# A change to a kernel

A Trainium2 kernel in raw Bass for eight cores. Each change is traced through the code before it is run; then its result is given, and at the end why.

## The inputs

From the reference program:

~~~python
kernel_name = 'mk_seq_postln_d1_jaxref_1024_51e3da'
def setup_inputs(seed: int = 0):
    np.random.seed(seed)
    _w = jnp.asarray
    def _L0_attn_setup():
        import jax, jax.numpy as jnp
        import numpy as np
        from jax import lax
        BATCH, LENGTH, D_MODEL = (2, 2048, 1024)
        D_STATE, D_CONV, D_INNER = (16, 4, 2048)
        key = jax.random.key(seed)
        ks = jax.random.split(key, 9)
        s = 0.02
        return {'x': jax.random.normal(ks[0], (BATCH, LENGTH, D_MODEL), jnp.float32), 'W_in': jax.random.normal(ks[1], (D_MODEL, 2 * D_INNER), jnp.float32) * s, 'conv_w': jax.random.normal(ks[2], (D_INNER, 1, D_CONV), jnp.float32) * s, 'conv_b': jax.random.normal(ks[3], (D_INNER,), jnp.float32) * s, 'W_xproj': jax.random.normal(ks[4], (D_INNER, 2 * D_STATE), jnp.float32) * s, 'W_dt': jax.random.normal(ks[5], (D_INNER, D_INNER), jnp.float32) * s, 'b_dt': jax.random.normal(ks[6], (D_INNER,), jnp.float32) * s, 'A_log': jnp.log(jnp.arange(1, D_STATE + 1, dtype=jnp.float32)), 'D_param': jnp.ones((D_INNER,), jnp.float32), 'W_out': jax.random.normal(ks[7], (D_INNER, D_MODEL), jnp.float32) * s}
    _L0_attn_in = _L0_attn_setup()
    def _L0_ffn_setup():
        import jax, jax.numpy as jnp
        import numpy as np
        TOP_K = 2
        key = jax.random.key(seed)
        ks = jax.random.split(key, 8)
        B, S, D = (2, 2048, 1024)
        N_r, N_s = (16, 2)
        u = jax.random.normal(ks[0], (B, S, D), dtype=jnp.float32)
        centroids = jax.random.normal(ks[1], (N_r, D), dtype=jnp.float32)
        expert_biases = jnp.zeros((N_r,), dtype=jnp.float32)
        Wr = jax.random.normal(ks[2], (N_r, D, D), dtype=jnp.float32) * (1.0 / np.sqrt(D))
        br = jax.random.normal(ks[3], (N_r, D), dtype=jnp.float32) * 0.01
        Ws = jax.random.normal(ks[4], (N_s, D, D), dtype=jnp.float32) * (1.0 / np.sqrt(D))
        bs = jax.random.normal(ks[5], (N_s, D), dtype=jnp.float32) * 0.01
        return {'u': u, 'centroids': centroids, 'expert_biases': expert_biases, 'Wr': Wr, 'br': br, 'Ws': Ws, 'bs': bs}
    _L0_ffn_in = _L0_ffn_setup()
    _d = {
        "L0_attn_x": _L0_attn_in["x"],
        "L0_attn_W_in": _L0_attn_in["W_in"],
        "L0_attn_conv_w": _L0_attn_in["conv_w"],
        "L0_attn_conv_b": _L0_attn_in["conv_b"],
        "L0_attn_W_xproj": _L0_attn_in["W_xproj"],
        "L0_attn_W_dt": _L0_attn_in["W_dt"],
        "L0_attn_b_dt": _L0_attn_in["b_dt"],
        "L0_attn_A_log": _L0_attn_in["A_log"],
        "L0_attn_D_param": _L0_attn_in["D_param"],
        "L0_attn_W_out": _L0_attn_in["W_out"],
        "L0_ffn_centroids": _L0_ffn_in["centroids"],
        "L0_ffn_expert_biases": _L0_ffn_in["expert_biases"],
        "L0_ffn_Wr": _L0_ffn_in["Wr"],
        "L0_ffn_br": _L0_ffn_in["br"],
        "L0_ffn_Ws": _L0_ffn_in["Ws"],
        "L0_ffn_bs": _L0_ffn_in["bs"],
    }
    _x0 = _d["L0_attn_x"]
    _d["L0_attn_x"] = jax.random.normal(jax.random.fold_in(jax.random.key(seed), 1), (4, 4096, 1024), dtype=_x0.dtype)
    del _x0
    return _d
~~~

## The kernel

This version passes the check below. Parts that the changes do not touch are left out, as marked.

~~~python
import contextlib
import numpy as np
import concourse.bass as bass
import concourse.mybir as mybir
from concourse.bass_utils import run_bass_kernel_spmd
F32 = mybir.dt.float32
BF16 = mybir.dt.bfloat16
I32 = mybir.dt.int32
ALU = mybir.AluOpType
AF = mybir.ActivationFunctionType
AX = mybir.AxisListType
D = 1024
C2 = 2048
NST = 16
TV = 4096
TA = 256
NCH = TV // TA
UW = 2 * TA
NU = 128
CT = C2 // 128
DT = D // 128
NEXP = 16
EPS = 1e-5
SPLIT = 11
NTX = 2 * SPLIT
NJX = 2 * NTX * 128 // 256
NBX = (2 * NTX * 128 + 16 * 255) // 256
NX = 3
NCV = 2
NDT = 2
RD = 10
RU = 12
RB = 4
RY = 6
RS = 3
RG = 3
LAG = 3
POOL_N = (2, 5, 8, 11, 14)
def tasks_at(nk, pk, k, u):
    out = []
    t = k + 1
    if t < nk:
        if u < 64 and u % 8 == 1:
            out.append(("xi", t, u // 8, 2))
        if u < 64 and u % 8 == 5:
            out.append(("cv", t, u // 8, 2))
        if u == 66:
            out.append(("bc", t, 0, 2))
        if k >= 0 and u >= 72 and (u - 72) % 7 == 0:
            out.append(("dt", t, (u - 72) // 7, 1))
    if k == 0 and u % 16 == 8 and u < 112:
        out.append(("dt", 0, u // 16 + 1, 2))
    if t < nk:
        if k >= 0 and u >= 69 and (u - 69) % 7 == 0 and u < 125:
            out.append(("dt", t, (u - 69) // 7, 0))
        if k < 0 and u == 69:
            out.append(("dt", t, 0, 2))
        if t >= pk and u == 124:
            out.append(("rs", t, 0, 2))
    if k >= pk and u in (10, 26, 42, 58, 74, 89, 109):
        out.append(("rs", k, (10, 26, 42, 58, 74, 89, 109).index(u) + 1, 2))
    return out
class Plan:
    def __init__(self, nk, pk):
        self.nk, self.pk = nk, pk
        self.use, self.step, self.slot = {}, {}, {}
        self.seq = {"x": [], "cv": [], "dt": []}
        self.at = []
        for g in range((nk + 1) * NU):
            ts = tasks_at(nk, pk, g // NU - 1, g % NU)
            self.at.append(ts)
            for kind, k, p, part in ts:
                key = (kind, k, p)
                if key not in self.use:
                    self.use[key] = len(self.use)
                    r = {"xi": "x", "rs": "x", "cv": "cv", "dt": "dt"}.get(kind)
                    if r:
                        self.slot[key] = len(self.seq[r])
                        self.seq[r].append(key)
                self.step[key] = g
        self.n = nk * NU
        self.r0 = pk * NU
        self.cd, self.cp = [], []
        d = q = 0
        for i in range(self.n):
            self.cd.append(d)
            self.cp.append(q)
            if i >= self.r0:
                if i % NST in POOL_N:
                    q += 1
                else:
                    d += 1
        self.nd, self.np = d, q
        self.hslot, self.hprev, held = [], [], {}
        for i in range(self.n):
            b = i % 5 if i < self.r0 else 3 + self.cp[i] % 2 if i % NST in POOL_N else self.cd[i] % 3
            self.hslot.append(b)
            self.hprev.append(held.get(b))
            held[b] = i
def build_nc():
# ... lines 101 to 103 left out
    dm = lambda n, s, t, k="ExternalInput": nc.dram_tensor(n, s, t, kind=k).ap()
# ... lines 105 to 136 left out
    PP = es.enter_context(nc.psum_tensor("PP", [128, 4096], F32))
    pb = [PP[:, i * 512:(i + 1) * 512] for i in range(8)]
    S = lambda n: es.enter_context(nc.semaphore(n))
# ... lines 140 to 160 left out
    s_mm = S("s_mm")
    s_ev = S("s_ev")
    s_halo = S("s_halo")
    s_u = S("s_u")
    s_xib = S("s_xib")
    s_e = S("s_e")
    s_d = S("s_d")
    s_sr = S("s_sr")
    s_dA = S("s_dA")
    s_keep = S("s_keep")
    s_ln = S("s_ln")
    s_first = S("s_first")
    s_fp = S("s_fp")
    s_put = S("s_put")
    s_b0 = [S(f"s_b0{i}") for i in range(2)]
    s_dbu = S("s_dbu")
    s_scan = S("s_scan")
    s_du = S("s_du")
# ... lines 179 to 229 left out
    def program(R, pl):
        esF = contextlib.ExitStack()
        NK, PK = pl.nk, pl.pk
        NN, R0 = pl.n, pl.r0
        USE, SLOT, STEP = pl.use, pl.slot, pl.step
        NPAIR = 8 * (NK - PK)
        NTT = 2 * (NK - PK)
        TCAP = NTT * 128
        NBLK = (2 * TCAP + 16 * 255) // 256
        NJ = 2 * TCAP // 256
        ids_hbm = ids_hbm_x[0:NEXP * TCAP // 2]
        sid128 = es.enter_context(nc.sbuf_tensor(f"sid128{R}", [128, 128], F32))
        sf = lambda n, s, t: esF.enter_context(nc.sbuf_tensor(n + R, s, t))
        colt = sf("colt", [128, 3 * CT + NST], F32)
        negA = sf("negA", [128, NST], F32)
# ... lines 245 to 251 left out
        xib = [sf(f"xib{i}", [128, CT * TA], BF16) for i in range(2)]
        u_b = [sf(f"u{i}", [128, UW], F32) for i in range(RU)]
        d_b = [sf(f"d{i}", [128, UW], F32) for i in range(RD)]
        du = [sf(f"du{i}", [128, UW], F32) for i in range(2)]
        dBu = [sf(f"dBu{i}", [128, UW], F32) for i in range(RB)]
        ym = [sf(f"ym{i}", [128, UW], F32) for i in range(RY)]
        hS = [sf(f"hS{i}", [128, UW], F32) for i in range(2)]
        sres = [sf(f"sres{i}", [128, UW], F32) for i in range(RS)]
        g_b = [sf(f"g{i}", [128, UW], BF16) for i in range(RG)]
        bcl = [sf(f"bcl{i}", [128, UW], F32) for i in range(NST)]
        b0 = [sf(f"b0{i}", [128, NST], F32) for i in range(2)]
        e0 = sf("e0", [128, RD * 2 * NST], F32)
        fpart = sf("fpart", [128, 4 * NST], F32)
        first = [sf(f"first{i}", [128, 2 * NST], F32) for i in range(2)]
        bcst = [sf(f"bcst{i}", [32, TA], F32) for i in range(2)]
        carry = sf("carry", [128, 2 * NU], F32)
# ... lines 268 to 272 left out
        half = lambda ap: ap.rearrange("p (c t) -> p c t", t=TA)
        rest = lambda ap: half(ap)[:, :, 1:TA]
        pairs = lambda ap: ap.rearrange("p (n c) -> p n c", c=2)
        decay = pb[0:2]
        hP = pb[2:5]
        yP = pb[5]
        dense = pb[6:8]
        def h_at(i):
            b = pl.hslot[i]
            return hP[b] if b < 3 else hS[b - 3][:]
        def ym_wait(e, i):
            if i % NST in POOL_N:
                e.wait_ge(s_ymp, pl.cp[i] + 1)
            else:
                e.wait_ge(s_ymd, pl.cd[i] + 1)
        def pool_front(ge):
            cast = lambda dst, src, sem: ge.dma_start(out=dst, in_=src).then_inc(sem, 16)
# ... lines 290 to 307 left out
            def make_dbu(i):
                q, n = i // NST, i % NST
                if n == 0:
                    ge.wait_ge(s_du, q + 1)
                ge.wait_ge(s_bc[n], 16 * (i // NU + 1))
                if i >= RB:
                    ge.wait_ge(s_scan, i - RB + 1)
                ge.tensor_tensor(rest(dBu[i % RB][:]), rest(du[q % 2][:]),
                                 bcl[n][:, 1:TA].rearrange("p (o t) -> p o t", o=1).broadcast_to([128, 2, TA - 1]),
                                 ALU.mult).then_inc(s_dbu, 1)
            def make_ym(i):
                ge.wait_ge(s_scan, i + 1)
                if i - R0 >= RY:
                    ge.wait_ge(s_ya, i - R0 - RY + 1)
                ge.tensor_tensor(half(ym[i % RY][:]), half(h_at(i)),
                                 bcl[i % NST][:, TA:].rearrange("p (o t) -> p o t", o=1).broadcast_to([128, 2, TA]),
                                 ALU.mult).then_inc(s_ymp, 1)
            make_dbu(0)
            make_dbu(1)
            for i in range(NN):
                if i + 2 < NN:
                    make_dbu(i + 2)
                j = i - 2
                if j >= R0 and j % NST in POOL_N:
                    make_ym(j)
# ... lines 333 to 343 left out
        def sp_front(sy):
            act = [[] for _ in range((NK + 1) * NU + NU)]
            sy.dma_start(out=sid128[:], in_=id128f).then_inc(s_const, 16)
            sy.dma_start(out=colt[:], in_=cols).then_inc(s_const, 16)
            def load_x(k):
# ... lines 349 to 370 left out
            def load_wcv(j):
                kind, k, p = pl.seq["cv"][j]
                if j >= NCV:
                    sy.wait_ge(s_mm, USE[pl.seq["cv"][j - NCV]] + 1)
                if k == 0:
                    sy.wait_ge(c_cv[p // 4], 16)
                sy.dma_start(out=wcv[j % NCV][:], in_=cv_bf[p]).then_inc(s_wcv[j % NCV], 16)
            def load_wdt(j):
                kind, k, p = pl.seq["dt"][j]
                if j >= NDT:
                    sy.wait_ge(s_mm, USE[pl.seq["dt"][j - NDT]] + 1)
                if k == 0:
                    sy.wait_ge(c_dt[p // 2], 16)
                sy.dma_start(out=wdt[j % NDT][:], in_=Wd_bf[p]).then_inc(s_wdt[j % NDT], 16)
            def store_bc(k):
                sy.wait_ge(s_ev, USE[("bc", k, 0)] + 1)
                sy.dma_start(out=bc_hbm[k], in_=bcst[k % 2][:]).then_inc(s_bcw, 16)
                sy.dma_start(out=b0_hbm[k:k + 1, :].rearrange("o n -> n o"),
                             in_=bcst[k % 2][0:NST, 0:1]).then_inc(s_bcw, 16)
            def load_b0(k):
                sy.wait_ge(s_bcw, 32 * (k + 1))
                if k >= 2:
                    sy.wait_ge(s_first, 8 * (k - 1))
                sy.dma_start(out=b0[k % 2][:],
                             in_=b0_hbm[k:k + 1, :].broadcast_to([128, NST])).then_inc(s_b0[k % 2], 16)
            def load_bc(k, n):
# ... lines 397 to 402 left out
                if k >= PK:
                    sy.dma_start(out=bcl[n][:].rearrange("p (j t) -> p j t", t=TA),
                                 in_=bc_hbm[k].rearrange("(j n) t -> n j t", n=NST)[n:n + 1]
                                 .broadcast_to([128, 2, TA])).then_inc(s_bc[n], 16)
                else:
                    sy.dma_start(out=bcl[n][:, 0:TA],
                                 in_=bc_hbm[k][n:n + 1, :].broadcast_to([128, TA])).then_inc(s_bc[n], 16)
            def store_g(r):
                k, p = PK + r // 8, r % 8
                sy.wait_ge(s_gate, r + 1)
                sy.dma_start(out=g_sp[k - PK][:, p * UW:(p + 1) * UW], in_=g_b[r % RG][:]).then_inc(s_gst[r % RG], 16)
            act[0].append((load_x, 0))
            for j in range(len(pl.seq["x"])):
# ... lines 416 to 419 left out
                act[50 if j < NDT else STEP[pl.seq["dt"][j - NDT]] + 1].append((load_wdt, j))
            act[64].append((load_x, 1))
            for k in range(NK):
                act[k * NU + 71].append((store_bc, k))
                act[k * NU + 73].append((load_b0, k))
                if k + 2 < NK:
                    act[(k + 1) * NU + 112].append((load_x, k + 2))
                for n in range(NST):
                    act[k * NU + (76 if k == 0 else 116 + n)].append((load_bc, k, n))
            for r in range(NPAIR):
                act[NU + R0 + NST * (r + 1) + 8].append((store_g, r))
            for todo in act:
                for f, *a in todo:
                    f(*a)
        def pe_front(te):
            def run(kind, k, p, part):
                key = (kind, k, p)
                t = USE[key]
                b = dense[t % 2]
                if part != 1 and t >= 2:
                    te.wait_ge(s_ev, t - 1)
                if kind in ("xi", "rs"):
                    j = SLOT[key]
# ... lines 443 to 468 left out
                if kind == "dt":
                    j = SLOT[key]
                    te.wait_ge(s_xib, 8 * (k + 1))
                    te.wait_ge(s_wdt[j % NDT], 16 * (j // NDT + 1))
                    for c in ((0, 1) if part == 2 else (part,)):
# ... lines 474 to 478 left out
                if part != 0:
                    mm.then_inc(s_mm, 1)
            def sum_y(i):
                q, n = i // NST, i % NST
                r = (i - R0) // NST
                ym_wait(te, i)
                if n == 0 and r >= 1:
                    te.wait_ge(s_gate, r)
                mm = te.matmul(yP, sid128[:], ym[i % RY][:], start=(n == 0), stop=(n == NST - 1))
                if n == 0:
                    te.wait_ge(s_u, q + 1)
                    for c in range(2):
                        ct = 2 * (q % 8) + c
                        mm = te.matmul(yP[:, c * TA:(c + 1) * TA], diagD[:, ct * 128:(ct + 1) * 128],
# ... lines 493 to 504 left out
        def act_front(se):
            se.wait_ge(s_const, 32)
            se.activation(out=negA[:], in_=Alog, func=AF.Exp).then_inc(s_expA, 1)
            se.wait_ge(s_negA, 1)
            se.wait_ge(s_init, 2)
            def evac(key):
                kind, k, p = key
                t = USE[key]
                b = dense[t % 2]
                q = 8 * k + p
                se.wait_ge(s_mm, t + 1)
                if kind == "xi":
                    if k >= 1:
                        se.wait_ge(s_mm, USE[("cv", k - 1, p)] + 1)
                        se.wait_ge(s_halo, k + 1)
                    se.activation(out=xr3[:, 2 * p:2 * p + 2, 3:3 + TA], in_=half(b),
                                  func=AF.Copy).then_inc(s_ev, 1)
                if kind == "cv":
                    if q >= RU:
                        se.wait_ge(s_du, q - RU + 1)
                        i = NST * (q - RU)
                        if i >= R0:
                            se.wait_ge(s_ya, i - R0 + 1)
                        se.wait_ge(s_xib, q - RU + 1)
                    for c in range(2):
                        ct = 2 * p + c
                        ins = se.activation(out=u_b[q % RU][:, c * TA:(c + 1) * TA],
                                            in_=b[:, c * TA:(c + 1) * TA],
                                            func=AF.Identity, bias=cvb_c[:, ct:ct + 1])
                    ins.then_inc(s_ev, 1)
                if kind == "bc":
                    if k >= 2:
                        se.wait_ge(s_bcw, 32 * (k - 1))
                    se.activation(out=bcst[k % 2][:], in_=b[0:32, 0:TA], func=AF.Copy).then_inc(s_ev, 1)
                    if k + 1 < NK:
                        se.wait_ge(s_mm, USE[("cv", k, 7)] + 1)
                        se.activation(out=xr3[:, :, 0:3], in_=xr3[:, :, TA:TA + 3],
                                      func=AF.Copy).then_inc(s_halo, 1)
                if kind == "dt":
                    if q >= RD:
                        se.wait_ge(s_du, q - RD + 1)
                        se.wait_ge(s_dA, NST * (q - RD + 1))
                    for c in range(2):
                        ct = 2 * p + c
                        ins = se.activation(out=d_b[q % RD][:, c * TA:(c + 1) * TA],
                                            in_=b[:, c * TA:(c + 1) * TA],
                                            func=AF.Exp, bias=bdt_c[:, ct:ct + 1])
                    ins.then_inc(s_ev, 1)
                    se.wait_ge(s_ev, t + 1)
                    se.activation(out=d_b[q % RD][:], in_=d_b[q % RD][:], func=AF.Ln,
                                  bias=1.0).then_inc(s_ln, 1)
                    se.wait_ge(s_ln, SLOT[key] + 1)
                    for c in range(2):
                        ins = se.activation(out=pairs(e0[:, (q % RD) * 32:(q % RD + 1) * 32])[:, :, c],
                                            in_=negA[:], func=AF.Exp,
                                            scale=d_b[q % RD][:, c * TA:c * TA + 1])
                    ins.then_inc(s_d, 1)
                if kind == "rs":
                    r = 8 * (k - PK) + p
                    if r >= RS:
                        se.wait_ge(s_gate, r - RS + 1)
                    se.activation(out=sres[r % RS][:], in_=b, func=AF.Copy).then_inc(s_ev, 1)
            def silu_u(q):
                se.wait_ge(s_ev, USE[("cv", q // 8, q % 8)] + 1)
                se.activation(out=u_b[q % RU][:], in_=u_b[q % RU][:], func=AF.Silu).then_inc(s_u, 1)
            def cast_u(q):
                k, p = q // 8, q % 8
                if k >= 2:
                    se.wait_ge(s_mm, USE[("dt", k - 2, 7)] + 1)
                se.wait_ge(s_u, q + 1)
                se.activation(out=xib[k % 2][:, p * UW:(p + 1) * UW], in_=u_b[q % RU][:],
                              func=AF.Copy).then_inc(s_xib, 1)
            def silu_res(r):
                se.wait_ge(s_ev, USE[("rs", PK + r // 8, r % 8)] + 1)
                se.activation(out=sres[r % RS][:], in_=sres[r % RS][:], func=AF.Silu).then_inc(s_sr, 1)
            def make_decay(i):
                q, n = i // NST, i % NST
                if n == 0:
                    se.wait_ge(s_d, SLOT[("dt", q // 8, q % 8)] + 1)
                if i >= 2:
                    se.wait_ge(s_scan, i - 1)
                se.activation(out=rest(decay[i % 2]), in_=rest(d_b[q % RD][:]), func=AF.Exp,
                              scale=negA[:, n:n + 1]).then_inc(s_dA, 1)
            def put_first(i):
                q, n = i // NST, i % NST
                if n == 0:
                    se.wait_ge(s_first, q + 1)
                if i >= RB:
                    se.wait_ge(s_scan, i - RB + 1)
                se.activation(out=half(dBu[i % RB][:])[:, :, 0:1],
                              in_=first[q % 2][:, 2 * n:2 * n + 2].rearrange("p (c o) -> p c o", o=1),
                              func=AF.Copy).then_inc(s_put, 1)
            def keep_carry(i):
                se.wait_ge(s_scan, i + 1)
                c = 2 * (i % NU)
                se.activation(out=carry[:, c:c + 2].rearrange("p (c o) -> p c o", o=1),
                              in_=half(h_at(i))[:, :, TA - 1:TA], func=AF.Copy).then_inc(s_keep, 1)
            for g in range((NK + 1) * NU):
                k, u = g // NU - 1, g % NU
                i = g - NU
                if i == 0:
                    make_decay(0)
                    put_first(0)
                    put_first(1)
                if i >= 0 and i + 1 < NN:
                    make_decay(i + 1)
                if i >= 0 and i + 2 < NN:
                    put_first(i + 2)
                if i >= 1:
                    keep_carry(i - 1)
                if g >= LAG:
                    for kind, tk, p, part in pl.at[g - LAG]:
                        if part != 0:
                            evac((kind, tk, p))
                if k + 1 < NK and u < 65 and u % 16 == 0 and u > 0:
                    q = 8 * (k + 1) + 2 * (u // 16 - 1)
                    silu_u(q)
                    silu_u(q + 1)
                if k >= PK and u % 16 == 0 and u > 0:
                    silu_res(8 * (k - PK) + u // 16)
                if k + 1 < NK and u < 65 and u % 16 == 0 and u > 0:
                    cast_u(q)
                    cast_u(q + 1)
                if k + 1 >= PK and k + 1 < NK and u == 127:
                    silu_res(8 * (k + 1 - PK))
            keep_carry(NN - 1)
        def dve_front(ve):
            ve.memset(xr3[:, :, 0:3], 0.0).then_inc(s_halo, 1)
            for b in range(2):
                ve.memset(half(decay[b])[:, :, 0:1], 0.0)
            ve.memset(carry[:], 0.0).then_inc(s_init, 1)
            ve.wait_ge(s_expA, 1)
            ve.tensor_scalar_mul(negA[:], negA[:], -1.0).then_inc(s_negA, 1)
            for ct in range(CT):
                dg = ve.tensor_scalar(diagD[:, ct * 128:(ct + 1) * 128], sid128[:], Dp_c[:, ct:ct + 1], None, ALU.mult)
            dg.then_inc(s_init, 1)
            ve.wait_ge(s_init, 2)
            def make_du(q):
                ve.wait_ge(s_u, q + 1)
                ve.wait_ge(s_d, SLOT[("dt", q // 8, q % 8)] + 1)
                if q >= 2:
                    ve.wait_ge(s_dbu, NST * (q - 1))
                ve.tensor_tensor(du[q % 2][:], d_b[q % RD][:], u_b[q % RU][:], ALU.mult).then_inc(s_du, 1)
            def make_first(q):
                k = q // 8
                ve.wait_ge(s_b0[k % 2], 16 * (k // 2 + 1))
                if q >= 8:
                    ve.wait_ge(s_keep, NST * (q - 7))
                if q >= 2:
                    ve.wait_ge(s_put, NST * (q - 1))
                ve.tensor_tensor(fpart[:, 0:32], e0[:, (q % RD) * 32:(q % RD + 1) * 32],
                                 carry[:, (q % 8) * 32:(q % 8 + 1) * 32], ALU.mult).then_inc(s_fp, 1)
                ve.wait_ge(s_du, q + 1)
                ve.tensor_tensor(pairs(fpart[:, 32:64]),
                                 b0[k % 2][:].rearrange("p (n o) -> p n o", o=1).broadcast_to([128, NST, 2]),
                                 half(du[q % 2][:])[:, :, 0].rearrange("p (o c) -> p o c", o=1).broadcast_to([128, NST, 2]),
                                 ALU.mult).then_inc(s_fp, 1)
                ve.wait_ge(s_fp, 2 * q + 2)
                ve.tensor_tensor(first[q % 2][:], fpart[:, 0:32], fpart[:, 32:64], ALU.add).then_inc(s_first, 1)
            def scan(i):
                ve.wait_ge(s_dbu, i + 1)
                ve.wait_ge(s_dA, i + 1)
                ve.wait_ge(s_put, i + 1)
                p = pl.hprev[i]
                if p is not None:
                    ve.wait_ge(s_keep, p + 1)
                    if p >= R0:
                        ym_wait(ve, p)
                ve.tensor_tensor_scan(out=h_at(i), data0=decay[i % 2], data1=dBu[i % RB][:], initial=0.0,
                                      op0=ALU.mult, op1=ALU.add).then_inc(s_scan, 1)
            def make_ym(i):
                ve.wait_ge(s_scan, i + 1)
                ve.wait_ge(s_keep, i + 1)
                ve.wait_ge(s_bc[i % NST], 16 * (i // NU + 1))
                if i - R0 >= RY:
                    ve.wait_ge(s_ya, i - R0 - RY + 1)
                ve.tensor_tensor(half(ym[i % RY][:]), half(h_at(i)),
                                 bcl[i % NST][:, TA:].rearrange("p (o t) -> p o t", o=1).broadcast_to([128, 2, TA]),
                                 ALU.mult).then_inc(s_ymd, 1)
            def gate(r):
                ve.wait_ge(s_ya, NST * (r + 1))
                ve.wait_ge(s_sr, r + 1)
                if r >= RG:
                    ve.wait_ge(s_gst[r % RG], 16 * (r // RG))
                ve.tensor_tensor(g_b[r % RG][:], yP, sres[r % RS][:], ALU.mult).then_inc(s_gate, 1)
            make_du(0)
            make_first(0)
            for i in range(NN):
                q, n = i // NST, i % NST
                scan(i)
                j = i - 2
                if j >= R0 and j % NST not in POOL_N:
                    make_ym(j)
                if n == 12 and i + 4 < NN:
                    make_du(q + 1)
                if n == 13 and i + 3 < NN:
                    make_first(q + 1)
                if n == 6 and i - NST >= R0:
                    gate((i - R0) // NST - 1)
            for j in range(NN - 2, NN):
                if j % NST not in POOL_N:
                    make_ym(j)
            gate(NPAIR - 1)
        def front_done(e):
            e.wait_ge(s_gate, NPAIR)
            for i in range(RG):
                e.wait_ge(s_gst[i], 16 * ((NPAIR - i + RG - 1) // RG))
            e.wait_ge(s_keep, NN)
            e.wait_ge(s_ya, NN - R0)
            e.wait_ge(s_mm, len(USE))
            e.wait_ge(s_ev, len(USE))
        esT = contextlib.ExitStack()
        esP = contextlib.ExitStack()
        esB = contextlib.ExitStack()
        tl = {}
        NSUB = 2 * NBLK
        def alloc_tail():
            st = lambda n, s, t: tl.setdefault(n, esT.enter_context(nc.sbuf_tensor(n + R, s, t)))
# ... lines 723 to 762 left out
            sp = lambda n, s, t: tl.setdefault(n, esP.enter_context(nc.sbuf_tensor(n + R, s, t)))
# ... lines 764 to 777 left out
        def alloc_blocks():
            sq = lambda n, s, t: tl.setdefault(n, esB.enter_context(nc.sbuf_tensor(n + R, s, t)))
            for i in range(3):
                sq(f"we{i}", [128, DT * D], BF16)
                sq(f"xg{i}", [128, 2 * D], BF16)
                sq(f"bT{i}", [128, D], BF16)
                sq(f"ys{i}", [128, 2 * D], F32)
            for i in range(4):
                sq(f"idt{i}", [128, 2], I32)
# ... lines 787 to 792 left out
            def load_g(c):
                if c >= 2:
                    sy.wait_ge(t_op, 2 * (c - 1))
                sy.dma_start(out=tl[f"gch{c % 2}"][:], in_=g_sp[c]).then_inc(t_g[c % 2], 16)
            def load_x1(i):
                if i >= 3:
                    sy.wait_ge(t_r, i - 2)
                sy.dma_start(out=tl[f"xt{i % 3}"][:],
                             in_=xtok[i * 128:(i + 1) * 128]).then_inc(t_x[i % 3], 16)
# ... lines 802 to 962 left out
            def sum_ws(q):
                ve.wait_ge(t_ws[q % 2], 32 * (q // 2 + 1))
                ve.tensor_tensor(tl["wsum"][:, q * D:(q + 1) * D], tl[f"wsa{q % 2}"], tl[f"wsb{q % 2}"],
                                 ALU.add).then_inc(t_wsum, 1)
# ... lines 967 to 1196 left out
            def ids(b):
                if b >= 4:
                    ge.wait_ge(t_xg[(b - 4) % 3], 32 * ((b - 4) // 3 + 1))
                ge.indirect_dma_start(
                    out=tl[f"idt{b % 4}"][:], out_offset=None, in_=ids_hbm,
                    in_offset=bass.IndirectOffsetOnAxis(ap=tl["idix"][:, b:b + 1], axis=0),
                ).then_inc(t_id[b % 4], 16)
# ... lines 1204 to 1235 left out
        PAIR = (0, 2, 6)
# ... lines 1237 to 1379 left out
    first = Plan(SPLIT, 0)
    second = Plan(NCH, SPLIT)
    blk = es.enter_context(nc.Block())
    def emit(_):
        role = nc.values_load(role_t[0:1, 0:1], min_val=0, max_val=1,
                              skip_runtime_bounds_check_because="the launch passes 0 or 1")
        with nc.If(role == 0):
            program("a", first)
        with nc.Else():
            program("b", second)
# ... lines 1390 to 1392 left out
def kernel(L0_attn_x, L0_attn_W_in, L0_attn_conv_w, L0_attn_conv_b,
# ... lines 1394 to 1397 left out
    B = x.shape[0]
# ... lines 1399 to 1428 left out
    for c in range(8):
# ... lines 1430 to 1432 left out
        tcon = np.tile(row, (128, 1))
# ... lines 1434 to 1453 left out
~~~

## The check

Each version is built for the chip and then run in the instruction-level simulator with its race detector on. The run must end, and the outputs must be finite and agree with the reference within bounds. A version can fail by a data race, a semaphore race, a deadlock, NaN or inf, wrong values, a read of memory that it has not written, or a refusal by the build. The simulator fills memory that was never written with NaN and refuses most reads of bytes that still belong to an earlier tile.

## Change 1, to the kernel above

~~~diff
--- before.py
+++ after.py
@@ -30,12 +30,15 @@
 NDT = 2
 RD = 10
 RU = 12
-RB = 4
+RB = 8
 RY = 6
 RS = 3
 RG = 3
 LAG = 3
 POOL_N = (2, 5, 8, 11, 14)
+RSG = 3
+AHEAD = 4
+CLAMP = 40.0
 def tasks_at(nk, pk, k, u):
     out = []
     t = k + 1
@@ -65,6 +68,7 @@
         self.nk, self.pk = nk, pk
         self.use, self.step, self.slot = {}, {}, {}
         self.seq = {"x": [], "cv": [], "dt": []}
+        self.sig = {}
         self.at = []
         for g in range((nk + 1) * NU):
             ts = tasks_at(nk, pk, g // NU - 1, g % NU)
@@ -78,6 +82,8 @@
                         self.slot[key] = len(self.seq[r])
                         self.seq[r].append(key)
                 self.step[key] = g
+                if part and kind in ("cv", "rs"):
+                    self.sig[key] = len(self.sig)
         self.n = nk * NU
         self.r0 = pk * NU
         self.cd, self.cp = [], []
@@ -92,8 +98,8 @@
                     d += 1
         self.nd, self.np = d, q
         self.hslot, self.hprev, held = [], [], {}
-        for i in range(self.n):
-            b = i % 5 if i < self.r0 else 3 + self.cp[i] % 2 if i % NST in POOL_N else self.cd[i] % 3
+        for i in range(self.r0, self.n):
+            b = 3 + self.cp[i] % 2 if i % NST in POOL_N else self.cd[i] % 3
             self.hslot.append(b)
             self.hprev.append(held.get(b))
             held[b] = i
@@ -161,11 +167,13 @@
     s_mm = S("s_mm")
     s_ev = S("s_ev")
     s_halo = S("s_halo")
-    s_u = S("s_u")
     s_xib = S("s_xib")
-    s_e = S("s_e")
+    s_re = S("s_re")
+    s_ex = S("s_ex")
+    s_lg = S("s_lg")
+    s_sg = S("s_sg")
+    s_mul = S("s_mul")
     s_d = S("s_d")
-    s_sr = S("s_sr")
     s_dA = S("s_dA")
     s_keep = S("s_keep")
     s_ln = S("s_ln")
@@ -253,8 +261,12 @@
         u_b = [sf(f"u{i}", [128, UW], F32) for i in range(RU)]
         d_b = [sf(f"d{i}", [128, UW], F32) for i in range(RD)]
         du = [sf(f"du{i}", [128, UW], F32) for i in range(2)]
-        dBu = [sf(f"dBu{i}", [128, UW], F32) for i in range(RB)]
-        ym = [sf(f"ym{i}", [128, UW], F32) for i in range(RY)]
+        dBuA = sf("dBu", [128, RB * UW], F32)
+        dBu = [dBuA[:, i * UW:(i + 1) * UW] for i in range(RB)]
+        ymA = sf("ym", [128, RY * UW], F32)
+        ym = [ymA[:, i * UW:(i + 1) * UW] for i in range(RY)]
+        sg = [sf(f"sg{i}", [128, UW], F32) for i in range(RSG)]
+        kcol = sf("kcol", [128, 1], F32)
         hS = [sf(f"hS{i}", [128, UW], F32) for i in range(2)]
         sres = [sf(f"sres{i}", [128, UW], F32) for i in range(RS)]
         g_b = [sf(f"g{i}", [128, UW], BF16) for i in range(RG)]
@@ -278,7 +290,9 @@
         yP = pb[5]
         dense = pb[6:8]
         def h_at(i):
-            b = pl.hslot[i]
+            if i < R0:
+                return ym[i % RY]
+            b = pl.hslot[i - R0]
             return hP[b] if b < 3 else hS[b - 3][:]
         def ym_wait(e, i):
             if i % NST in POOL_N:
@@ -312,21 +326,45 @@
                 ge.wait_ge(s_bc[n], 16 * (i // NU + 1))
                 if i >= RB:
                     ge.wait_ge(s_scan, i - RB + 1)
-                ge.tensor_tensor(rest(dBu[i % RB][:]), rest(du[q % 2][:]),
+                ge.tensor_tensor(rest(dBu[i % RB]), rest(du[q % 2][:]),
                                  bcl[n][:, 1:TA].rearrange("p (o t) -> p o t", o=1).broadcast_to([128, 2, TA - 1]),
                                  ALU.mult).then_inc(s_dbu, 1)
             def make_ym(i):
                 ge.wait_ge(s_scan, i + 1)
                 if i - R0 >= RY:
                     ge.wait_ge(s_ya, i - R0 - RY + 1)
-                ge.tensor_tensor(half(ym[i % RY][:]), half(h_at(i)),
+                elif R0:
+                    ge.wait_ge(s_keep, R0)
+                ge.tensor_tensor(half(ym[i % RY]), half(h_at(i)),
                                  bcl[i % NST][:, TA:].rearrange("p (o t) -> p o t", o=1).broadcast_to([128, 2, TA]),
                                  ALU.mult).then_inc(s_ymp, 1)
-            make_dbu(0)
-            make_dbu(1)
+            def make_first(q):
+                k = q // 8
+                ge.wait_ge(s_b0[k % 2], 16 * (k // 2 + 1))
+                ge.wait_ge(s_d, SLOT[("dt", k, q % 8)] + 1)
+                if q >= 8:
+                    ge.wait_ge(s_keep, NST * (q - 7))
+                if q >= 1:
+                    ge.wait_ge(s_first, q)
+                ge.tensor_tensor(fpart[:, 0:32], e0[:, (q % RD) * 32:(q % RD + 1) * 32],
+                                 carry[:, (q % 8) * 32:(q % 8 + 1) * 32], ALU.mult).then_inc(s_fp, 1)
+                ge.wait_ge(s_du, q + 1)
+                ge.tensor_tensor(pairs(fpart[:, 32:64]),
+                                 b0[k % 2][:].rearrange("p (n o) -> p n o", o=1).broadcast_to([128, NST, 2]),
+                                 half(du[q % 2][:])[:, :, 0].rearrange("p (o c) -> p o c", o=1).broadcast_to([128, NST, 2]),
+                                 ALU.mult).then_inc(s_fp, 1)
+                ge.wait_ge(s_fp, 2 * q + 2)
+                if q >= 2:
+                    ge.wait_ge(s_put, 4 * (q - 1))
+                ge.tensor_tensor(first[q % 2][:], fpart[:, 0:32], fpart[:, 32:64], ALU.add).then_inc(s_first, 1)
+            make_first(0)
+            for i in range(AHEAD):
+                make_dbu(i)
             for i in range(NN):
-                if i + 2 < NN:
-                    make_dbu(i + 2)
+                if i + AHEAD < NN:
+                    make_dbu(i + AHEAD)
+                if i % NST == 10 and i + NST < NN:
+                    make_first(i // NST + 1)
                 j = i - 2
                 if j >= R0 and j % NST in POOL_N:
                     make_ym(j)
@@ -484,9 +522,9 @@
                 ym_wait(te, i)
                 if n == 0 and r >= 1:
                     te.wait_ge(s_gate, r)
-                mm = te.matmul(yP, sid128[:], ym[i % RY][:], start=(n == 0), stop=(n == NST - 1))
+                mm = te.matmul(yP, sid128[:], ym[i % RY], start=(n == 0), stop=(n == NST - 1))
                 if n == 0:
-                    te.wait_ge(s_u, q + 1)
+                    te.wait_ge(s_mul, pl.sig[("cv", q // 8, q % 8)] + 1)
                     for c in range(2):
                         ct = 2 * (q % 8) + c
                         mm = te.matmul(yP[:, c * TA:(c + 1) * TA], diagD[:, ct * 128:(ct + 1) * 128],
@@ -550,33 +588,49 @@
                                             in_=b[:, c * TA:(c + 1) * TA],
                                             func=AF.Exp, bias=bdt_c[:, ct:ct + 1])
                     ins.then_inc(s_ev, 1)
-                    se.wait_ge(s_ev, t + 1)
-                    se.activation(out=d_b[q % RD][:], in_=d_b[q % RD][:], func=AF.Ln,
-                                  bias=1.0).then_inc(s_ln, 1)
-                    se.wait_ge(s_ln, SLOT[key] + 1)
-                    for c in range(2):
-                        ins = se.activation(out=pairs(e0[:, (q % RD) * 32:(q % RD + 1) * 32])[:, :, c],
-                                            in_=negA[:], func=AF.Exp,
-                                            scale=d_b[q % RD][:, c * TA:c * TA + 1])
-                    ins.then_inc(s_d, 1)
                 if kind == "rs":
                     r = 8 * (k - PK) + p
                     if r >= RS:
                         se.wait_ge(s_gate, r - RS + 1)
                     se.activation(out=sres[r % RS][:], in_=b, func=AF.Copy).then_inc(s_ev, 1)
-            def silu_u(q):
-                se.wait_ge(s_ev, USE[("cv", q // 8, q % 8)] + 1)
-                se.activation(out=u_b[q % RU][:], in_=u_b[q % RU][:], func=AF.Silu).then_inc(s_u, 1)
-            def cast_u(q):
-                k, p = q // 8, q % 8
-                if k >= 2:
-                    se.wait_ge(s_mm, USE[("dt", k - 2, 7)] + 1)
-                se.wait_ge(s_u, q + 1)
-                se.activation(out=xib[k % 2][:, p * UW:(p + 1) * UW], in_=u_b[q % RU][:],
-                              func=AF.Copy).then_inc(s_xib, 1)
-            def silu_res(r):
-                se.wait_ge(s_ev, USE[("rs", PK + r // 8, r % 8)] + 1)
-                se.activation(out=sres[r % RS][:], in_=sres[r % RS][:], func=AF.Silu).then_inc(s_sr, 1)
+            def log_delta(key):
+                q = 8 * key[1] + key[2]
+                se.wait_ge(s_ev, USE[key] + 1)
+                se.activation(out=d_b[q % RD][:], in_=d_b[q % RD][:], func=AF.Ln, bias=1.0).then_inc(s_ln, 1)
+            def first_decay(key):
+                q = 8 * key[1] + key[2]
+                se.wait_ge(s_ln, SLOT[key] + 1)
+                if q >= RD:
+                    se.wait_ge(s_first, q - RD + 1)
+                for c in range(2):
+                    ins = se.activation(out=pairs(e0[:, (q % RD) * 32:(q % RD + 1) * 32])[:, :, c],
+                                        in_=negA[:], func=AF.Exp,
+                                        scale=d_b[q % RD][:, c * TA:c * TA + 1])
+                ins.then_inc(s_d, 1)
+            def sig_in(key):
+                kind, k, p = key
+                if kind == "cv":
+                    return u_b[(8 * k + p) % RU][:]
+                return sres[(8 * (k - PK) + p) % RS][:]
+            def sig_clamp(key):
+                j = pl.sig[key]
+                se.wait_ge(s_ev, USE[key] + 1)
+                if j >= RSG:
+                    se.wait_ge(s_mul, j - RSG + 1)
+                se.activation(out=sg[j % RSG][:], in_=sig_in(key), func=AF.Relu, bias=kcol[:]).then_inc(s_re, 1)
+            def sig_exp(key):
+                j = pl.sig[key]
+                se.wait_ge(s_re, j + 1)
+                se.activation(out=sg[j % RSG][:], in_=sg[j % RSG][:], func=AF.Exp, scale=-1.0,
+                              bias=kcol[:]).then_inc(s_ex, 1)
+            def sig_log(key):
+                j = pl.sig[key]
+                se.wait_ge(s_ex, j + 1)
+                se.activation(out=sg[j % RSG][:], in_=sg[j % RSG][:], func=AF.Ln, bias=1.0).then_inc(s_lg, 1)
+            def sig_out(key):
+                j = pl.sig[key]
+                se.wait_ge(s_lg, j + 1)
+                se.activation(out=sg[j % RSG][:], in_=sg[j % RSG][:], func=AF.Exp, scale=-1.0).then_inc(s_sg, 1)
             def make_decay(i):
                 q, n = i // NST, i % NST
                 if n == 0:
@@ -585,53 +639,70 @@
                     se.wait_ge(s_scan, i - 1)
                 se.activation(out=rest(decay[i % 2]), in_=rest(d_b[q % RD][:]), func=AF.Exp,
                               scale=negA[:, n:n + 1]).then_inc(s_dA, 1)
-            def put_first(i):
-                q, n = i // NST, i % NST
-                if n == 0:
-                    se.wait_ge(s_first, q + 1)
-                if i >= RB:
-                    se.wait_ge(s_scan, i - RB + 1)
-                se.activation(out=half(dBu[i % RB][:])[:, :, 0:1],
-                              in_=first[q % 2][:, 2 * n:2 * n + 2].rearrange("p (c o) -> p c o", o=1),
+            def put_first(g):
+                q = g // 4
+                se.wait_ge(s_first, q + 1)
+                if g >= 2:
+                    se.wait_ge(s_scan, 4 * g - 4)
+                c = 8 * (g % 4)
+                se.activation(out=dBuA[:, 4 * (g % 2) * UW:4 * (g % 2 + 1) * UW].rearrange("p (a c t) -> p a c t", c=2, t=TA)[:, :, :, 0],
+                              in_=first[q % 2][:, c:c + 8].rearrange("p (a c) -> p a c", c=2),
                               func=AF.Copy).then_inc(s_put, 1)
+            def keep_two(i):
+                se.wait_ge(s_scan, i + 2)
+                c = 2 * (i % NU)
+                w = i % RY
+                se.activation(out=carry[:, c:c + 4].rearrange("p (a c) -> p a c", c=2),
+                              in_=ymA[:, w * UW:(w + 2) * UW].rearrange("p (a c t) -> p a c t", c=2, t=TA)[:, :, :, TA - 1],
+                              func=AF.Copy).then_inc(s_keep, 2)
             def keep_carry(i):
                 se.wait_ge(s_scan, i + 1)
                 c = 2 * (i % NU)
                 se.activation(out=carry[:, c:c + 2].rearrange("p (c o) -> p c o", o=1),
                               in_=half(h_at(i))[:, :, TA - 1:TA], func=AF.Copy).then_inc(s_keep, 1)
             for g in range((NK + 1) * NU):
-                k, u = g // NU - 1, g % NU
                 i = g - NU
                 if i == 0:
                     make_decay(0)
                     put_first(0)
-                    put_first(1)
                 if i >= 0 and i + 1 < NN:
                     make_decay(i + 1)
-                if i >= 0 and i + 2 < NN:
-                    put_first(i + 2)
-                if i >= 1:
+                if i >= 0 and i % 4 == 2 and i + 2 < NN:
+                    put_first(i // 4 + 1)
+                if i > R0:
                     keep_carry(i - 1)
+                elif i > 0 and i % 2 == 0:
+                    keep_two(i - 2)
                 if g >= LAG:
                     for kind, tk, p, part in pl.at[g - LAG]:
-                        if part != 0:
+                        if part:
                             evac((kind, tk, p))
-                if k + 1 < NK and u < 65 and u % 16 == 0 and u > 0:
-                    q = 8 * (k + 1) + 2 * (u // 16 - 1)
-                    silu_u(q)
-                    silu_u(q + 1)
-                if k >= PK and u % 16 == 0 and u > 0:
-                    silu_res(8 * (k - PK) + u // 16)
-                if k + 1 < NK and u < 65 and u % 16 == 0 and u > 0:
-                    cast_u(q)
-                    cast_u(q + 1)
-                if k + 1 >= PK and k + 1 < NK and u == 127:
-                    silu_res(8 * (k + 1 - PK))
+                if g >= LAG + 1:
+                    for kind, tk, p, part in pl.at[g - LAG - 1]:
+                        if part and kind == "dt":
+                            log_delta((kind, tk, p))
+                        if kind in ("cv", "rs"):
+                            sig_clamp((kind, tk, p))
+                if g >= LAG + 2:
+                    for kind, tk, p, part in pl.at[g - LAG - 2]:
+                        if part and kind == "dt":
+                            first_decay((kind, tk, p))
+                        if kind in ("cv", "rs"):
+                            sig_exp((kind, tk, p))
+                if g >= LAG + 3:
+                    for kind, tk, p, part in pl.at[g - LAG - 3]:
+                        if kind in ("cv", "rs"):
+                            sig_log((kind, tk, p))
+                if g >= LAG + 4:
+                    for kind, tk, p, part in pl.at[g - LAG - 4]:
+                        if kind in ("cv", "rs"):
+                            sig_out((kind, tk, p))
             keep_carry(NN - 1)
         def dve_front(ve):
             ve.memset(xr3[:, :, 0:3], 0.0).then_inc(s_halo, 1)
             for b in range(2):
                 ve.memset(half(decay[b])[:, :, 0:1], 0.0)
+            ve.memset(kcol[:], CLAMP)
             ve.memset(carry[:], 0.0).then_inc(s_init, 1)
             ve.wait_ge(s_expA, 1)
             ve.tensor_scalar_mul(negA[:], negA[:], -1.0).then_inc(s_negA, 1)
@@ -640,37 +711,39 @@
             dg.then_inc(s_init, 1)
             ve.wait_ge(s_init, 2)
             def make_du(q):
-                ve.wait_ge(s_u, q + 1)
-                ve.wait_ge(s_d, SLOT[("dt", q // 8, q % 8)] + 1)
+                ve.wait_ge(s_mul, pl.sig[("cv", q // 8, q % 8)] + 1)
+                ve.wait_ge(s_ln, SLOT[("dt", q // 8, q % 8)] + 1)
                 if q >= 2:
                     ve.wait_ge(s_dbu, NST * (q - 1))
+                    ve.wait_ge(s_first, q - 1)
                 ve.tensor_tensor(du[q % 2][:], d_b[q % RD][:], u_b[q % RU][:], ALU.mult).then_inc(s_du, 1)
-            def make_first(q):
-                k = q // 8
-                ve.wait_ge(s_b0[k % 2], 16 * (k // 2 + 1))
-                if q >= 8:
-                    ve.wait_ge(s_keep, NST * (q - 7))
-                if q >= 2:
-                    ve.wait_ge(s_put, NST * (q - 1))
-                ve.tensor_tensor(fpart[:, 0:32], e0[:, (q % RD) * 32:(q % RD + 1) * 32],
-                                 carry[:, (q % 8) * 32:(q % 8 + 1) * 32], ALU.mult).then_inc(s_fp, 1)
-                ve.wait_ge(s_du, q + 1)
-                ve.tensor_tensor(pairs(fpart[:, 32:64]),
-                                 b0[k % 2][:].rearrange("p (n o) -> p n o", o=1).broadcast_to([128, NST, 2]),
-                                 half(du[q % 2][:])[:, :, 0].rearrange("p (o c) -> p o c", o=1).broadcast_to([128, NST, 2]),
-                                 ALU.mult).then_inc(s_fp, 1)
-                ve.wait_ge(s_fp, 2 * q + 2)
-                ve.tensor_tensor(first[q % 2][:], fpart[:, 0:32], fpart[:, 32:64], ALU.add).then_inc(s_first, 1)
+            def mul_sig(key):
+                kind, k, p = key
+                j = pl.sig[key]
+                ve.wait_ge(s_sg, j + 1)
+                if kind == "cv":
+                    q = 8 * k + p
+                    ve.tensor_tensor(u_b[q % RU][:], u_b[q % RU][:], sg[j % RSG][:], ALU.mult).then_inc(s_mul, 1)
+                else:
+                    r = 8 * (k - PK) + p
+                    ve.tensor_tensor(sres[r % RS][:], sres[r % RS][:], sg[j % RSG][:], ALU.mult).then_inc(s_mul, 1)
+            def cast_u(key):
+                kind, k, p = key
+                if k >= 2:
+                    ve.wait_ge(s_mm, USE[("dt", k - 2, 7)] + 1)
+                ve.wait_ge(s_mul, pl.sig[key] + 1)
+                ve.tensor_copy(xib[k % 2][:, p * UW:(p + 1) * UW], u_b[(8 * k + p) % RU][:]).then_inc(s_xib, 1)
             def scan(i):
                 ve.wait_ge(s_dbu, i + 1)
                 ve.wait_ge(s_dA, i + 1)
-                ve.wait_ge(s_put, i + 1)
-                p = pl.hprev[i]
+                ve.wait_ge(s_put, i // 4 + 1)
+                if RY <= i < R0:
+                    ve.wait_ge(s_keep, i - RY + 1)
+                p = pl.hprev[i - R0] if i >= R0 else None
                 if p is not None:
                     ve.wait_ge(s_keep, p + 1)
-                    if p >= R0:
-                        ym_wait(ve, p)
-                ve.tensor_tensor_scan(out=h_at(i), data0=decay[i % 2], data1=dBu[i % RB][:], initial=0.0,
+                    ym_wait(ve, p)
+                ve.tensor_tensor_scan(out=h_at(i), data0=decay[i % 2], data1=dBu[i % RB], initial=0.0,
                                       op0=ALU.mult, op1=ALU.add).then_inc(s_scan, 1)
             def make_ym(i):
                 ve.wait_ge(s_scan, i + 1)
@@ -678,29 +751,39 @@
                 ve.wait_ge(s_bc[i % NST], 16 * (i // NU + 1))
                 if i - R0 >= RY:
                     ve.wait_ge(s_ya, i - R0 - RY + 1)
-                ve.tensor_tensor(half(ym[i % RY][:]), half(h_at(i)),
+                elif R0:
+                    ve.wait_ge(s_keep, R0)
+                ve.tensor_tensor(half(ym[i % RY]), half(h_at(i)),
                                  bcl[i % NST][:, TA:].rearrange("p (o t) -> p o t", o=1).broadcast_to([128, 2, TA]),
                                  ALU.mult).then_inc(s_ymd, 1)
             def gate(r):
                 ve.wait_ge(s_ya, NST * (r + 1))
-                ve.wait_ge(s_sr, r + 1)
+                ve.wait_ge(s_mul, pl.sig[("rs", PK + r // 8, r % 8)] + 1)
                 if r >= RG:
                     ve.wait_ge(s_gst[r % RG], 16 * (r // RG))
                 ve.tensor_tensor(g_b[r % RG][:], yP, sres[r % RS][:], ALU.mult).then_inc(s_gate, 1)
-            make_du(0)
-            make_first(0)
-            for i in range(NN):
+            for g in range((NK + 1) * NU):
+                i = g - NU
                 q, n = i // NST, i % NST
-                scan(i)
+                if i == 0:
+                    make_du(0)
+                if i >= 0:
+                    scan(i)
                 j = i - 2
                 if j >= R0 and j % NST not in POOL_N:
                     make_ym(j)
-                if n == 12 and i + 4 < NN:
+                if i >= 0 and n == 7 and i + NST < NN:
                     make_du(q + 1)
-                if n == 13 and i + 3 < NN:
-                    make_first(q + 1)
                 if n == 6 and i - NST >= R0:
                     gate((i - R0) // NST - 1)
+                if g >= LAG + 6:
+                    for kind, tk, p, part in pl.at[g - LAG - 6]:
+                        if kind in ("cv", "rs"):
+                            mul_sig((kind, tk, p))
+                if g >= LAG + 7:
+                    for kind, tk, p, part in pl.at[g - LAG - 7]:
+                        if kind == "cv":
+                            cast_u((kind, tk, p))
             for j in range(NN - 2, NN):
                 if j % NST not in POOL_N:
                     make_ym(j)
~~~

### Trace

1. The diff in order.
- Constants: `RB` 4→8, new `RSG = 3`, `AHEAD = 4`, `CLAMP`. `tasks_at` is not altered.
- `Plan`: `sig` numbers the cv and rs tasks; `hslot`/`hprev` cover only `range(self.r0, self.n)`.
- Semaphores: `s_u`, `s_e`, `s_sr` go; `s_re`, `s_ex`, `s_lg`, `s_sg`, `s_mul` come.
- Buffers: `dBuA` and `ymA` become flat tensors; `sg` (3 slots) and `kcol` are new.
- `h_at`: scans below `R0` go to `ym[i % RY]`.
- GpSimd: `make_dbu` runs 4 ahead; `make_first` moves here from VectorE.
- TensorE: `sum_y` waits on `s_mul`.
- ScalarE: Silu is replaced by Relu/Exp/Ln/Exp, one step apart; the Ln and first decay of dt move to later steps; `put_first` works in groups of four; `keep_two` is new.
- VectorE: the loop runs over `g`; `make_du` moves from `n == 12` to `n == 7`; `mul_sig` and `cast_u` are new.

2. `Plan`. `h_at` reads `pl.hslot[i - R0]` only for `i >= R0`, and `scan` reads `pl.hprev[i - R0]` under the same test. The list starts at r0, so index 0 belongs to i = R0. No index falls outside.

3. `kcol`. It is written by `ve.memset(kcol[:], CLAMP)` before `ve.memset(carry[:], 0.0).then_inc(s_init, 1)`. ScalarE passes `se.wait_ge(s_init, 2)` first. The second `s_init` increment follows later VectorE work on diagD, so the write precedes the first Relu read.

4. `dBuA` groups. Group g writes column 0 of slots 4*(g%2) to 4*(g%2)+3. Its predecessor is group g-2, whose last scan is 4g-5. The wait `se.wait_ge(s_scan, 4 * g - 4)` demands exactly those scans. For g=2 that is s_scan >= 4, scans 0..3. GpSimd writes columns 1..255 under `s_scan >= i - 7`; the two writers touch disjoint columns. A scan waits `s_put >= i // 4 + 1`, which covers its group.

5. `keep_two`. With R0=1408, it runs at even i from 2 to 1408 and reads slots w and w+1 with w in {0, 2, 4}. It waits s_scan >= i+2 for its argument and raises `s_keep` by 2. Scan i then needs s_keep >= i-5; for i=6 that is 1, met at 2. At i=1409 `keep_carry(1408)` takes over. The count stays one per scan. The Trainium skill gives compute increments as 1; an increment of 2 on an activation is a build question that the lines do not settle.

6. `first` and `fpart` on GpSimd. `make_first(q)` waits s_first >= q before overwriting `fpart`, s_fp >= 2q+2 before adding, and s_put >= 4(q-1) before overwriting `first[q % 2]`; four groups per q make that all of q-2. `du[q % 2]` is guarded in `make_du` by s_dbu >= 16(q-1) and s_first >= q-1. Those buffers close.

7. The prologue of VectorE. cv(0,p) has step g = 8p+5. `sig_clamp`, `sig_exp`, `sig_log`, `sig_out` fall at g+4..g+7, `mul_sig` at g+9, `cast_u` at g+10. For p=7 the cast falls at 71 in VectorE's list, before `make_du(0)` at g=128. dt(0,0) at u=69 waits s_xib >= 8 on TensorE; ScalarE evacuates it at g=72, takes the log at 73, and writes e0 at 74. `make_du(0)` and `make_first(0)` can run.

8. Does the earlier `make_du` still get its delta in the first chunk? `tasks_at` still holds `if k == 0 and u % 16 == 8 and u < 112: out.append(("dt", 0, u // 16 + 1, 2))`. With u=8 that is dt(0,1), at g = 128+8 = 136. The only other task giving a chunk-0 dt is u == 69 with k < 0, which gives p=0. So dt(0,1) first exists at g=136, with SLOT 1.
- ScalarE evacuates it with `pl.at[g - LAG]`, at g=139, i=11.
- `log_delta` uses `pl.at[g - LAG - 1]`, at g=140, i=12. It is the only increment of `s_ln`.

9. VectorE side. The line is `if i >= 0 and n == 7 and i + NST < NN: make_du(q + 1)`. At i=7, q=0, this calls `make_du(1)` right after scan(7). Its wait is `ve.wait_ge(s_ln, SLOT[("dt", q // 8, q % 8)] + 1)`, i.e. s_ln >= 2. dt(0,0) has raised it to 1. VectorE stops there with s_scan at 8.

10. ScalarE side. Can it reach i=12 with s_scan at 8? At iteration i it issues `make_decay(i + 1)` before any evac, and that waits `se.wait_ge(s_scan, i - 1)` with its own argument.
- i=7: make_decay(8) needs 7. Met.
- i=8: make_decay(9) needs 8. Met. `keep_two(6)` or `keep_carry(7)` needs s_scan >= 8. Met.
- i=9: make_decay(10) needs s_scan >= 9, i.e. scan(8). VectorE issues scan(8) only after `make_du(1)`.

ScalarE therefore stops at i=9, three iterations before the log. VectorE waits for s_ln from ScalarE, and ScalarE waits for s_scan from VectorE. The Trainium skill describes both queues as strict FIFO, so neither passes its blocked instruction.

11. Could another engine raise either count? `s_scan` is raised only in `scan` on VectorE, and `s_ln` only in `log_delta`. In the version before, `make_du(1)` came after scan(12), while the log sat with the evac at i=11, whose make_decay(12) needed only s_scan >= 11; that order had a way through, and five steps of it are now gone while the log went one step later. Both plans, `Plan(SPLIT, 0)` and `Plan(NCH, SPLIT)`, have the same k == 0 tasks, so every core stops alike.

12. Remaining places. In later chunks dt(t,p) is complete at u = 72+7p of the chunk before, logged by u=125, so the move to n == 7 is harmless there; only chunk 0 is tight. `mul_sig` for rs(0,0) in the first role falls at VectorE i=5, after `sig_out` at ScalarE i=3, and does not block. SBUF grows by 4 slots of dBu and 3 of sg, 14 KiB per partition, plus kcol; left-out allocations prevent a total.

13. Weighing. The cycle of steps 8 to 10 does not depend on timing: s_ln stays at 1 and s_scan at 8 on every schedule, before any output is made. The unresolved space total and the increment of 2 could bring a refusal first, but nothing printed shows either. No unordered access appeared in the part of the run reached. The forecast is a hang early in the first chunk of the scan.

Verdict before the run: it deadlocks (chance of passing: 3 in 100).

### Result

The version deadlocked.

~~~text
DeadlockException: Deadlock detected!
simulate(): machine quiescent with 5 timeline(s) still parked — deadlock:
  Core 0: ACT waits for DVE, DVE waits for ACT.
  The program has branches, so an instruction said to be still to come may never run.
  Core 0: ACT is stuck at I-19489 (EventSemaphore, just before kernel.py:640): s_scan (Sem169) is 8 and must be >= 9. DVE I-29862 (TensorScalarPtr, kernel.py:746) would add 1, but comes 7 instructions after I-29855, where DVE is stuck; 3447 more instructions would add to it.
  Core 0: DVE is stuck at I-29855 (EventSemaphore, just before kernel.py:719): s_ln (Sem162) is 1 and must be >= 2. ACT I-19523 (Activation, kernel.py:599) would add 1, but comes 34 instructions after I-19489, where ACT is stuck; 214 more instructions would add to it.
  Core 0: PE is stuck at I-8709 (EventSemaphore, just before kernel.py:525): s_ymd (Sem171) is 4 and must be >= 5. DVE I-29867 (TensorTensor, kernel.py:756) would add 1, but comes 12 instructions after I-29855, where DVE is stuck; 1403 more instructions would add to it.
  Core 0: PL is stuck at I-140 (EventSemaphore, just before kernel.py:349): s_d (Sem159) is 1 and must be >= 2. ACT I-19534 (Activation, kernel.py:606) would add 1, but comes 45 instructions after I-19489, where ACT is stuck; 214 more instructions would add to it.
  Core 0: SP is stuck at I-6730 (EventSemaphore, just before kernel.py:407): s_mm (Sem150) is 23 and must be >= 24. PE I-8729 (Matmult, kernel.py:485) would add 1, but comes 20 instructions after I-8709, where PE is stuck; 779 more instructions would add to it.
~~~

## Trying a fix

Steps 8 to 10 found it: DVE waits s_ln >= 2 in make_du(1), ACT waits s_scan >= 9 in make_decay(10). Chunk-0 deltas need n == 12. The same slip: cast_u at u=71 likely feeds bc at 66, evacuated at ACT's 69 before make_decay(71); move mul_sig and cast_u earlier.

~~~diff
--- before.py
+++ after.py
@@ -773,14 +773,14 @@
                 if j >= R0 and j % NST not in POOL_N:
                     make_ym(j)
-                if i >= 0 and n == 7 and i + NST < NN:
+                if i >= 0 and n == (12 if q < 7 else 7) and i + NST < NN:
                     make_du(q + 1)
                 if n == 6 and i - NST >= R0:
                     gate((i - R0) // NST - 1)
-                if g >= LAG + 6:
-                    for kind, tk, p, part in pl.at[g - LAG - 6]:
+                if g >= LAG + 4:
+                    for kind, tk, p, part in pl.at[g - LAG - 4]:
                         if kind in ("cv", "rs"):
                             mul_sig((kind, tk, p))
-                if g >= LAG + 7:
-                    for kind, tk, p, part in pl.at[g - LAG - 7]:
+                if g >= LAG + 5:
+                    for kind, tk, p, part in pl.at[g - LAG - 5]:
                         if kind == "cv":
                             cast_u((kind, tk, p))
~~~

ACT's log at i=12 needs scans 0 to 11, so make_du after scan(12) can proceed; later chunks keep n == 7. For cv at u=61, mul_sig at 68 follows ACT's sig_out, and the cast at 69 needs only make_decay(69), issued before the bc evacuation. All buffer waits remain. The build accepted the space and the increment of 2. The left-out bc wait, sum_y order and load_bc waits remain the risk, as do races in parts never reached. Chance of passing: 77 in 100.

The patched version passed the check.

The patched version passed, not run on a chip. The edit to `make_du` cures the cycle and gives up the early delta product for chunk 0. "Chunk-0 deltas need n == 12" is too strong: after scan(11), `s_scan` is 12, which meets the log's step. "Needs only make_decay(69)" is false: `scan(69)` also waits on `s_dbu` and `s_put`. The `mul_sig` and `cast_u` hunks, a guess at the left-out `bc` wait, were never tested alone.

## Why change 1 failed

What decides the case is that a wait placed on one engine must be met by an increment which the other engine can reach with the progress already signalled. It comes from the code's waits plus the Trainium skill's strict FIFO queues for ScalarE and VectorE.

Before the change, the Ln followed the evac at i = 11, where `make_decay(12)` needed 11 scans, and `make_du(1)` came after scan(12). A chip would hang on the same waits (not run).

The trace in hindsight. The forecast of a hang was right, and steps 8 to 10 decided it. One reason in step 11 is false: the two plans do not have the same k == 0 tasks, since only `Plan(SPLIT, 0)` has rs(0, 1) to rs(0, 7) there. Their chunk-0 dt tasks are the same, which is all that the cycle needs.

Step 12's "only chunk 0 is tight" holds for the move of `make_du`, but the step counted only the logs of dt and not the casts: cv(t,7) at u = 61 is cast on VectorE at u = 71, while TensorE's dt(t,0) at u = 69 already waits for that `s_xib` count, and `bc` stands at u = 66. The patched version casts at u = 69. The `bc` branch is not printed and the first run stopped earlier, so whether the old place would have blocked is not shown.

The first run settles two open doubts: a program was built and simulated, so neither the uncounted space total nor the increment of 2 in `keep_two` was refused by the build. Step 11's claim that every core stops alike rests on the code; the message shows Core 0 only. The data orderings closed in steps 4 to 6 were exercised only up to the stall in that run; the patched version leaves those lines unchanged and passed.

To carry over. When a consumer is moved earlier in one engine's program, or its producer a step later in another's, recount for the first chunk, where tasks have their own schedule, and for the later chunks too, whether the producer's engine can reach that step with the progress the blocked consumer has already signalled.
